# A change to a kernel

A Trainium2 kernel in raw Bass for eight cores. Each change is traced through the code before it is run; then its result is given, and at the end why.

## The inputs

From the reference program:

~~~python
kernel_name = 'mk_seq_postln_d1_jaxref_2048_37e4fd'
def setup_inputs(seed: int = 0):
    np.random.seed(seed)
    _w = jnp.asarray
    def _L0_attn_setup():
        import jax, jax.numpy as jnp
        import numpy as np
        D_MODEL = 2048
        HEADS = 16
        HEAD_DIM = D_MODEL // HEADS
        key = jax.random.key(seed)
        k1, k2, k3 = jax.random.split(key, 3)
        B, S = (1, 2048)
        x = jax.random.normal(k1, (B, S, D_MODEL), dtype=jnp.float32)
        Wqkv_w = jax.random.normal(k2, (D_MODEL + 2 * HEAD_DIM, D_MODEL), dtype=jnp.float32) * D_MODEL ** (-0.5)
        Wqkv_b = jnp.zeros((D_MODEL + 2 * HEAD_DIM,), dtype=jnp.float32)
        out_w = jax.random.normal(k3, (D_MODEL, D_MODEL), dtype=jnp.float32) * D_MODEL ** (-0.5)
        out_b = jnp.zeros((D_MODEL,), dtype=jnp.float32)
        return {'x': x, 'Wqkv_w': Wqkv_w, 'Wqkv_b': Wqkv_b, 'out_w': out_w, 'out_b': out_b}
    _L0_attn_in = _L0_attn_setup()
    def _L0_ffn_setup():
        import jax, jax.numpy as jnp
        import numpy as np
        N_HEAD = 16
        N_EMBD = 2048
        R = 8
        HEAD_DIM = N_EMBD // N_HEAD
        D_STD = HEAD_DIM - R
        THRESHOLD = 0.1
        B, T = (4, 1024)
        key = jax.random.key(seed)
        k1, k2, k3, k4, k5 = jax.random.split(key, 5)
        fused_dim = 2 * N_HEAD * D_STD + N_EMBD + 2 * N_HEAD * R
        x = jax.random.normal(k1, (B, T, N_EMBD), dtype=jnp.float32)
        Wa = jax.random.normal(k2, (N_EMBD, fused_dim), dtype=jnp.float32) * 0.02
        Wp = jax.random.normal(k3, (N_EMBD, N_EMBD), dtype=jnp.float32) * 0.02
        w_std = jax.random.uniform(k4, (N_HEAD,), dtype=jnp.float32, minval=0.3, maxval=0.7)
        w_rec = jax.random.uniform(k5, (N_HEAD,), dtype=jnp.float32)
        return {'x': x, 'Wa': Wa, 'Wp': Wp, 'w_std': w_std, 'w_rec': w_rec}
    _L0_ffn_in = _L0_ffn_setup()
    _d = {
        "L0_attn_x": _L0_attn_in["x"],
        "L0_attn_Wqkv_w": _L0_attn_in["Wqkv_w"],
        "L0_attn_Wqkv_b": _L0_attn_in["Wqkv_b"],
        "L0_attn_out_w": _L0_attn_in["out_w"],
        "L0_attn_out_b": _L0_attn_in["out_b"],
        "L0_ffn_Wa": _L0_ffn_in["Wa"],
        "L0_ffn_Wp": _L0_ffn_in["Wp"],
        "L0_ffn_w_std": _L0_ffn_in["w_std"],
        "L0_ffn_w_rec": _L0_ffn_in["w_rec"],
    }
    _x0 = _d["L0_attn_x"]
    _d["L0_attn_x"] = jax.random.normal(jax.random.fold_in(jax.random.key(seed), 1), (8, 2048, 2048), dtype=_x0.dtype)
    del _x0
    return _d
~~~

## The kernel

This version passes the check below. Parts that the changes do not touch are left out, as marked.

~~~python
import math
import contextlib
from collections import deque
import numpy as np
import concourse.bass as bass
import concourse.mybir as mybir
from concourse.bass_utils import run_bass_kernel_spmd
F32 = mybir.dt.float32
BF16 = mybir.dt.bfloat16
AF = mybir.ActivationFunctionType
ALU = mybir.AluOpType
AX = mybir.AxisListType
S = 2048
D = 2048
H = 16
NCH = D // 128
NJ = S // 128
NW = S // 512
# ... lines 19 to 24 left out
WS0 = B0 + 65536
WV0 = WS0 + 3 * 4096
X0 = WV0 + 8192
class Prog:
    def __init__(self, nc):
# ... lines 30 to 35 stand in the diff
    def do(self, eng, fn, waits=(), inc=None, inc_by=1):
        flat = []
        for t in waits:
            if t is None:
                continue
            if isinstance(t, list):
                flat.extend(x for x in t if x is not None)
# ... lines 43 to 45 left out
        if inc is not None:
            self.sem(inc)
            self.counts[inc] += inc_by
            tokv = (inc, self.counts[inc])
        self.items[eng].append((fn, flat, inc, inc_by))
        return tokv
    def pe(self, fn, waits=(), inc=True):
        return self.do("tensor", fn, waits=waits, inc="mm" if inc else None)
    def ve(self, fn, waits=()):
        return self.do("vector", fn, waits=waits, inc="ve")
    def ac(self, fn, waits=()):
        return self.do("scalar", fn, waits=waits, inc="ac")
    def gp(self, fn, waits=()):
        return self.do("gpsimd", fn, waits=waits, inc="gp")
    def dma(self, eng, sem, out_ap, in_ap, waits=(), **kw):
        def fn(e, out_ap=out_ap, in_ap=in_ap, kw=kw):
            return e.dma_start(out_ap, in_ap, **kw)
        return self.do(eng, fn, waits=waits, inc=sem, inc_by=16)
    def emit(self):
        nc = self.nc
        with contextlib.ExitStack() as es:
            handles = {n: es.enter_context(nc.semaphore(n)) for n in self.counts}
            with nc.Block() as block:
                for eng_name in ENGINES:
# ... lines 70 to 72 left out
                    def body(eng, items=items):
                        waited = {}
                        for fn, waits, inc, inc_by in items:
                            for (sname, val) in waits:
                                if waited.get(sname, 0) < val:
# ... lines 78 to 91 left out
STEPS = head_steps()
NST = len(STEPS)
WIN_END = [max(i for i, s in enumerate(STEPS) if s[0] == w) for w in range(NW)]
WIN_BEG = [min(i for i, s in enumerate(STEPS) if s[0] == w) for w in range(NW)]
def pieces(w, kind, chunk):
    if kind == "full":
        return [(chunk, 0, 0, 512), (chunk + 1, 0, 512, 512)]
    if kind == "a":
        return [(chunk, 0, 0, 512), (chunk + 1, 128, 512, 384)]
    return [(chunk, 256, 0, 256), (chunk + 1, 384, 256, 128)]
def build_program():
    nc = bass.Bass("TRN2", target_bir_lowering=False)
    x_d = nc.dram_tensor("x", [S, D], F32, kind="ExternalInput")
    xT_d = nc.dram_tensor("xT", [NW, 128, NCH, 512], F32, kind="ExternalInput")
# ... lines 106 to 122 stand in the diff
    cpos = [CONST0]
    def const(name, shape, dt):
        size = 4 if dt == F32 else 2
        for n in shape[1:]:
            size *= n
        off = cpos[0]
        cpos[0] += (size + 31) // 32 * 32
        assert cpos[0] <= A0
        return at(name, shape, dt, off)
    bqk = const("bqk_sb", [128, 18], F32)
    bqs = const("bqs", [128, H], F32)
    bv = const("bv_sb", [128, 128], F32)
    strip = const("strip", [128, 224], BF16)
    csel = const("csel_sb", [128, H], F32)
    wrecb = const("wrec_sb", [128, H], F32)
    colk = const("colk", [128, H], F32)
    colq = const("colq", [128, H], F32)
# ... lines 140 to 146 stand in the diff
    lnm = [const(f"lnm{i}", [128, 1], F32) for i in range(2)]
    lms = [const(f"lms{i}", [128, 1], F32) for i in range(2)]
    lvar = [const(f"lvar{i}", [128, 1], F32) for i in range(2)]
    lrec = [const(f"lrec{i}", [128, 1], F32) for i in range(2)]
    linv = [const(f"linv{i}", [128, 1], F32) for i in range(2)]
    bufA = at("bufA", [128, H * S], BF16, A0)
    bufB = at("bufB", [128, H * S], BF16, B0)
    ws = [at(f"ws{i}", [128, NCH * 128], BF16, WS0 + 4096 * i) for i in range(3)]
    wk1 = at("wk1", [128, NCH * 128], BF16, WV0)
    wv1 = at("wv1", [128, NCH * 128], BF16, WV0 + 4096)
    wv2 = at("wv2", [128, NCH * 256], BF16, WV0)
    def row(name, off, cols, dt):
        return at(name, [128, cols], dt, X0 + off)
    kT = row("kT", 0, S, BF16)
    v1 = row("v1", 4096, S, BF16)
    q1 = [row(f"q1_{i}", 8192 + 4096 * i, S, BF16) for i in range(2)]
    pt1 = [row(f"pt1_{i}", 16384 + 2048 * i, 1024, BF16) for i in range(4)]
    acc1 = row("acc1", 32768, 1024, F32)
    hi1 = row("hi1", 36864, 512, BF16)
    lo1 = row("lo1", 37888, 512, BF16)
    cf1 = [row(f"cf1_{i}", 38912 + 2048 * i, 512, F32) for i in range(5)]
    cf1.append(row("cf1_5", 55296, 512, F32))
    rb1 = [row(f"rb1_{i}", 49152 + 2048 * i, 512, F32) for i in range(2)]
    r41 = row("r41", 53248, 512, F32)
# ... lines 171 to 177 stand in the diff
    pt2 = [row(f"pt2_{i}", 28672 + 2048 * i, 1024, BF16) for i in range(4)]
    acc2 = row("acc2", 36864, 1024, F32)
    hi2 = row("hi2", 40960, 512, BF16)
    lo2 = row("lo2", 41984, 512, BF16)
    cf2 = [row(f"cf2_{i}", 43008 + 2048 * i, 512, F32) for i in range(5)]
    rb2 = [row("rb2", 53248, 512, F32)]
    r42 = row("r42", 55296, 512, F32)
# ... lines 185 to 188 left out
    pj = [ps("pj0", 512), ps("pj1", 512)]
    c_ps = ps("c_ps", 512)
    l_ps = ps("l_ps", 512)
    banks = [pj[0][:, :], pj[1][:, :], s_ps[0][:, 0:512], s_ps[0][:, 512:1024],
             s_ps[1][:, 0:512], s_ps[1][:, 512:1024], c_ps[:, :], l_ps[:, :]]
    bank_free = [None] * 8
    pj_free = [None, None]
    pj_turn = [0]
    def next_pj():
        b = pj_turn[0] % 2
        pj_turn[0] += 1
        return b
# ... lines 201 to 206 left out
    def load_x(w, parts):
        n = NCH // parts
        for i in range(parts):
            t = P.dma("gpsimd", f"xt{w}_{i}", xT3[:, i * n:(i + 1) * n, w * 512:(w + 1) * 512],
# ... lines 211 to 213 left out
    tok_wk = P.dma("gpsimd", "lwk", wk1[:, :], wq_d[16, :, :])
    load_x(0, 4)
    tok_wv = P.dma("gpsimd", "lwv", wv1[:, :], wq_d[17, :, :])
    ws_tok = [None] * 3
    ws_tok[0] = P.dma("gpsimd", "ws0", ws[0][:, :], wq_d[0, :, :])
    load_x(1, 2)
    load_x(2, 2)
# ... lines 221 to 226 stand in the diff
    t0 = P.ve(lambda v: v.tensor_scalar_max(csel[:, :], csel[:, :], 1e-8), waits=[tok_cs])
    tok_m01 = P.ve(lambda v: v.tensor_single_scalar(m01[:, :], wrecb[:, :], 0.1, ALU.is_gt),
                   waits=[tok_wr])
    tok_ck = P.ac(lambda s: s.activation(colk[:, :], csel[:, :], AF.Sqrt), waits=[t0])
    tok_cq = P.ac(lambda s: s.mul(colq[:, :], colk[:, :], ISQ), waits=[tok_ck])
    def gen_proj(lhs, rhs, waits_of, evac, free_after=None):
        b = next_pj()
        tok = None
        for c in range(NCH):
            wt = waits_of(c)
            if c == 0:
                wt = wt + [pj_free[b]]
            tok = P.pe(lambda t, c=c, b=b: t.matmul(pj[b][:, :], lhs(c), rhs(c),
                                                    start=(c == 0), stop=(c == NCH - 1)),
                       waits=wt, inc=(c == NCH - 1))
            if c == NCH - 1:
                pj_free[b] = evac(pj[b], tok)
                if free_after is not None:
                    free_after(tok)
            yield 1.0
    def run(gen):
        for _ in gen:
# ... lines 249 to 264 stand in the diff
            self.pt_pe = [None] * 4
            self.pt_ve = [None] * 4
            self.c_free = None
            self.cf_ok = {}
            self.cf_free = [None] * len(cf)
            self.hl_src_read = None
            self.hl_free = None
            self.hi_ok = None
            self.lo_ok = None
            self.fold_ok = None
            self.l_tok = {}
            self.r_tok, self.ro_tok = {}, {}
            self.rb_ok = {}
            self.rb_free = [None] * len(rb)
            self.norm_tok = {}
# ... lines 280 to 285 left out
        def feed(self, target):
            while self.used < target:
                cost = next(self.stream, None) if self.stream is not None else None
                if cost is None:
                    self.stream = None
                    cost = target - self.used
                self.used += cost
                while self.inserts and self.inserts[0][0] <= self.used:
                    self.inserts.popleft()[1]()
        def insert(self, after, fn):
# ... lines 296 to 324 stand in the diff
            if i == 0:
                self.shift(h)
            sp = s_ps[g % 2]
            q, k = self.qbuf(h), self.kbuf(h)
            pcs = pieces(w, kind, chunk)
            def mm(t):
                last = None
                for (c, q0, o, n) in pcs:
                    last = t.matmul(sp[:, o:o + n], k[:, c * 128:(c + 1) * 128],
                                    q[:, w * 512 + q0:w * 512 + q0 + n], start=True, stop=True)
                return last
            self.s_tok[g] = P.pe(mm, waits=[self.q_ok[(h, w)], self.k_ok[(h, chunk // 4)],
                                            self.exp_tok.get(g - 2)] +
                                 ([bank_free[2 + 2 * (g % 2)], bank_free[3 + 2 * (g % 2)]]
# ... lines 339 to 344 left out
            self.exp_tok[g] = P.ac(lambda s: s.activation(pt[:, 0:n], sp[:, 0:n], AF.Exp,
                                                          bias=mbias[h % 2][:, :]),
                                   waits=[self.s_tok[g], self.mb_ok[h], self.pt_pe[b],
                                          self.pt_ve[b]] + (self.first_pt if g < 4 else []))
            ok = self.exp_tok[g]
            if kind != "full":
                step = pcs[1][2]
                blk = pt[:, 0:2 * step].rearrange("p (b n) -> p b n", b=2)[:, :, 0:128]
                ok = P.gp(lambda g_: g_.affine_select(
                    out=blk, in_=blk, pattern=[[0, 2], [1, 128]], compare_op=ALU.is_ge,
                    fill=0.0, base=0, channel_multiplier=-1), waits=[ok])
            self.p_ok[g] = ok
            self.sums(g)
        def sums(self, g):
            h, i = g // NST, g % NST
            w, kind, chunk = STEPS[i]
# ... lines 361 to 364 left out
            if w == 0:
# ... lines 366 to 370 left out
                else:
                    t1 = P.ve(lambda v: v.tensor_add(acc[:, 768:1024], acc[:, 768:1024],
                                                     pt[:, 0:256]), waits=[ok, self.acc_ok])
# ... lines 374 to 386 left out
            elif kind == "full":
                t = P.ve(lambda v: v.tensor_add(acc[:, :], acc[:, :], pt[:, :]),
                         waits=[ok, self.acc_ok])
            elif kind == "a":
                P.ve(lambda v: v.tensor_add(acc[:, 0:512], acc[:, 0:512], pt[:, 0:512]),
                     waits=[ok, self.acc_ok])
                t = P.ve(lambda v: v.tensor_add(acc[:, 640:1024], acc[:, 640:1024],
                                                pt[:, 512:896]))
            else:
                P.ve(lambda v: v.tensor_add(acc[:, 256:512], acc[:, 256:512], pt[:, 0:256]),
                     waits=[ok, self.acc_ok])
                t = P.ve(lambda v: v.tensor_add(acc[:, 896:1024], acc[:, 896:1024],
                                                pt[:, 256:384]))
            self.acc_ok = t
            self.pt_ve[g % 4] = t
            if i == WIN_END[w]:
                if w > 0:
                    t = P.ve(lambda v: v.tensor_add(acc[:, 0:512], acc[:, 0:512],
                                                    acc[:, 512:1024]), waits=[t])
                self.fold_ok = t
        def split_hi(self, w):
            src = self.acc[:, 512:1024] if w == 0 else self.acc[:, 0:512]
            self.hi_ok = P.ac(lambda s: s.copy(self.hi[:, :], src),
                              waits=[self.fold_ok, self.hl_free])
        def split_lo(self, w):
            src = self.acc[:, 512:1024] if w == 0 else self.acc[:, 0:512]
            self.lo_ok = P.ve(lambda v: v.tensor_sub(self.lo[:, :], src, self.hi[:, :]),
                              waits=[self.hi_ok, self.fold_ok, self.hl_free])
# ... lines 415 to 447 stand in the diff
            pt = self.pt[g % 4]
            pcs = pieces(w, kind, chunk)
            beg, end = i == WIN_BEG[w], i == WIN_END[w]
            def mm(t):
                last = None
                for n_, (c, q0, o, n) in enumerate(pcs):
                    last = t.matmul(c_ps[:, q0:q0 + n], self.vbuf(h)[:, c * 128:(c + 1) * 128],
                                    pt[:, o:o + n], start=(beg and n_ == 0),
                                    stop=(end and n_ == 1))
                return last
            t = P.pe(mm, waits=[self.p_ok[g], self.v_ok[(h, chunk)], self.v_ok[(h, chunk + 1)]] +
                     ([self.c_free, bank_free[6]] if beg else []))
# ... lines 460 to 468 stand in the diff
            h, i = g // NST, g % NST
# ... lines 470 to 481 stand in the diff
            for g in range(n):
                h, i = g // NST, g % NST
                if g + 1 < n:
                    self.scores(g + 1)
                if i in WIN_END:
                    self.split_hi(WIN_END.index(i))
                self.side(g)
                self.feed(target(h, i))
                self.values(g)
                if i in self.L_AT:
# ... lines 492 to 507 stand in the diff
        ws_tok[n % 3] = P.dma("gpsimd", f"ws{n % 3}", ws[n % 3][:, :], src, waits=[tok_free])
    def q1_group(h, w):
        wt = ws[h % 3]
        lw = ws_tok[h % 3]
        def evac(b, tok):
            at1.q_ok[(h, w)] = P.ac(lambda s: s.activation(
                q1[h % 2][:, w * 512:(w + 1) * 512], b[:, :], AF.Identity,
                bias=bqs[:, h:h + 1], scale=ISQ),
                waits=[tok, tok_bqs, at1.s_done.get((h - 2, w))])
            return at1.q_ok[(h, w)]
        def after(tok):
            if w == NW - 1 and h + 3 < H:
                load_ws(h + 3, wq_d[h + 3, :, :], tok)
            if w == NW - 1 and h == H - 1:
                at1.proj_end = tok
        return gen_proj(lambda c: wt[:, c * 128:(c + 1) * 128], lambda c: xt(c, w),
                        lambda c: [lw, tok_x[(w, c)]], evac, after)
    def k1_group(w):
        def evac(b, tok):
            t = P.ac(lambda s: s.activation(kT[:, w * 512:(w + 1) * 512], b[:, :], AF.Identity,
                                            bias=bqk[:, 16:17]), waits=[tok] + tok_small)
# ... lines 529 to 533 left out
    def v1_group(w):
        b = next_pj()
        t = None
        for j in range(4):
            def mm(te, j=j):
                last = None
                for c in range(NCH):
                    s0 = c * S + w * 512 + j * 128
                    last = te.matmul(pj[b][:, j * 128:(j + 1) * 128], bufB[:, s0:s0 + 128],
                                     wv1[:, c * 128:(c + 1) * 128],
                                     start=(c == 0), stop=(c == NCH - 1))
                return last
            t = P.pe(mm, waits=[tok_wv, tok_x[(w, NCH - 1)], pj_free[b]])
        o = 4 * w * 128
        t = P.ve(lambda v: v.tensor_add(
            v1[:, o:o + 512].rearrange("p (j f) -> p j f", j=4),
            pj[b][:, :].rearrange("p (j f) -> p j f", j=4),
            bv[:, :].unsqueeze(1).broadcast_to([128, 4, 128])), waits=[t] + tok_small)
        for j in range(4):
# ... lines 553 to 564 stand in the diff
        for h in range(1, H):
            for w in range(2 if h == 1 else 0, NW):
# ... lines 567 to 581 stand in the diff
        state = {"zrel": [None] * 4, "sq": None}
        def next_bank():
            b = turn[0] % 8
            turn[0] += 1
            return b
        def heads(b, j, ew, hs, waits, inc):
            def mm(t):
                last = None
                for h in hs:
                    last = t.matmul(banks[b], ctx[:, h * S + j * 128:h * S + (j + 1) * 128],
                                    wbuf[:, (ew * H + h) * 512:(ew * H + h + 1) * 512],
                                    start=(h == 0), stop=(h == H - 1))
                return last
            return P.pe(mm, waits=waits, inc=inc)
        def load_z(j, waits):
            ztok[j % 4] = P.dma("sync", f"zl{j % 4}", zs[j % 4][:, :],
                                resid[j * 128:(j + 1) * 128, :], waits=waits)
        def add_bias(j):
            if bias_tok is not None:
                z = zs[j % 4]
                ztok[j % 4] = P.gp(lambda g: g.tensor_add(z[:, :], z[:, :], bo[:, :]),
                                   waits=[ztok[j % 4], bias_tok])
        def evict(b, j, ew, tok):
# ... lines 605 to 607 left out
            t = P.ve(lambda v: v.scalar_tensor_tensor(zc, banks[b], 1.0, zc, op0=ALU.mult,
                                                      op1=ALU.add, accum_out=cs[:, ew:ew + 1]),
                     waits=[tok, ztok[j % 4]])
# ... lines 611 to 619 left out
        def layernorm(j):
            e = j % 2
            z = zs[j % 4]
            cs, cq = cols(j)
            a = P.ve(lambda v: v.reduce_sum(lsum[e][:, :], cs[:, :], axis=AX.X),
                     waits=[state[("stt", j)]])
            a = P.ve(lambda v: v.tensor_scalar_mul(lnm[e][:, :], lsum[e][:, :], -1.0 / D),
                     waits=[a])
            a = P.ve(lambda v: v.tensor_scalar(lms[e][:, :], lnm[e][:, :], lnm[e][:, :], EPS,
                                               op0=ALU.mult, op1=ALU.subtract), waits=[a])
            q = P.ve(lambda v: v.reduce_sum(lsq[e][:, :], cq[:, :], axis=AX.X),
                     waits=[state[("sq", j)]])
            a = P.ve(lambda v: v.scalar_tensor_tensor(lvar[e][:, :], lsq[e][:, :], 1.0 / D,
                                                      lms[e][:, :], op0=ALU.mult,
                                                      op1=ALU.subtract), waits=[a, q])
            a = P.ve(lambda v: v.reciprocal(lrec[e][:, :], lvar[e][:, :]), waits=[a])
            a = P.ac(lambda s: s.activation(linv[e][:, :], lrec[e][:, :], AF.Sqrt), waits=[a])
# ... lines 637 to 644 stand in the diff
                for j in range(4):
                    heads(bs[j], j, 0, range(H - 1),
# ... lines 647 to 656 stand in the diff
                for j in range(4):
                    evict(bs[j], j, 0, ts[j])
            else:
                for j in range(4):
                    t = heads(bs[j], j, ew, range(H), [w_tok[ew], bank_free[bs[j]]], True)
                    evict(bs[j], j, ew, t)
                    if ew == 3:
                        state[("pe", j)] = t
        for j in range(4):
            state["pe"] = state[("pe", j)]
            layernorm(j)
            if j + 4 < NJ:
                load_z(j + 4, state["zrel"][j])
                add_bias(j + 4)
        for j in range(4, NJ):
            for ew in range(4):
                b = next_bank()
                t = heads(b, j, ew, range(H), [bank_free[b]], True)
                evict(b, j, ew, t)
                state["pe"] = t
            layernorm(j)
            if j + 4 < NJ:
                load_z(j + 4, state["zrel"][j % 4])
                add_bias(j + 4)
# ... lines 681 to 701 stand in the diff
        jb = j % 2
        tok_store = P.dma("sync", f"st{j % 4}", x2_d[j * 128:(j + 1) * 128, :], z[:, :],
                          waits=[tok])
        tok_bf = P.ac(lambda s: s.copy(x2bf[jb][:, :], z[:, :]),
                      waits=[tok, st1["tp"][jb]])
        st1["tp"][jb] = P.dma(
            "sync", f"tp{jb}",
            bufA[:, :].rearrange("p (c s) -> p c s", c=NCH)[:, :, j * 128:(j + 1) * 128],
            x2bf[jb][:, :].rearrange("p (c f) -> p c f", c=NCH),
# ... lines 711 to 722 stand in the diff
    def slot(h, which):
        return (2 * h + which) % 3
    blend_ok = {}
    def blend(h):
# ... lines 727 to 729 left out
        a = P.ve(lambda v: v.tensor_sub(lt, kt, qt),
                 waits=[ws_tok[slot(h, 0)], ws_tok[slot(h, 1)], tok_m01, blend_ok.get(h - 1)])
        a = P.ve(lambda v: v.tensor_scalar_mul(lt, lt, m01[:, h:h + 1]), waits=[a])
        P.ve(lambda v: v.tensor_add(qt, qt, lt), waits=[a])
        blend_ok[h] = P.ve(lambda v: v.tensor_sub(kt, kt, lt), waits=[a])
    def x2_waits(w):
        return [x2t_ok[4 * w + j] for j in range(4)]
    zguard = {("q", 0): zrel1[0], ("k", 0): zrel1[0], ("k", 1): zrel1[2], ("q", 1): zrel1[3]}
    vguard = [zrel1[1], zrel1[1] + zrel1[2], zrel1[2]]
    def qk2_group(h, w, kind):
# ... lines 740 to 743 left out
        def evac(b, tok):
            prev = at2.s_done.get((h - 2, w if kind == "q" else NW - 1))
            t = P.ac(lambda s: s.activation(buf[:, w * 512:(w + 1) * 512], b[:, :], AF.Copy,
                                            scale=col[:, h:h + 1]),
                     waits=[tok, tok_cq, prev] + zguard[(kind, h % 2)])
# ... lines 749 to 762 left out
    def v2_pair(g, t0):
        b = next_pj()
        tok = None
        for n in range(2 * NCH):
            tt, c = n // NCH, n % NCH
            s0 = c * S + (t0 + tt) * 128
            wt = [tok_wv2[0], x2t_ok[t0 + tt]] + ([pj_free[b]] if n == 0 else [])
            tok = P.pe(lambda t, tt=tt, c=c, s0=s0: t.matmul(
                pj[b][:, tt * 256:(tt + 1) * 256], bufA[:, s0:s0 + 128],
                wv2[:, c * 256:(c + 1) * 256], start=(c == 0), stop=(c == NCH - 1)),
                waits=wt, inc=(n == 2 * NCH - 1))
            if n == 2 * NCH - 1:
                for i in range(2):
                    h = 2 * g + i
                    src = pj[b][:, :].rearrange("p (t f) -> p t f", t=2)[:, :, i * 128:(i + 1) * 128]
                    dst = v2[h % 3][:, t0 * 128:(t0 + 2) * 128].rearrange("p (t f) -> p t f", t=2)
                    te = P.ve(lambda v, src=src, dst=dst: v.tensor_copy(dst, src),
                              waits=[tok, at2.pv_done.get(h - 3)] + vguard[h % 3])
                    at2.v_ok[(h, t0)] = te
                    at2.v_ok[(h, t0 + 1)] = te
                pj_free[b] = te
                if t0 == NJ - 2 and g + 1 < H // 2:
                    tok_wv2[0] = P.dma("gpsimd", "lwk", wv2[:, :], wv_d[g + 1, :, :], waits=[tok])
            yield 0.5
    blend(0)
    for w in range(3):
        run(qk2_group(0, w, "q"))
    for w in range(3):
        run(qk2_group(0, w, "k"))
    for t in range(0, 12, 2):
        run(v2_pair(0, t))
    run(qk2_group(0, 3, "q"))
# ... lines 795 to 802 stand in the diff
            for kind in ("q", "k"):
# ... lines 804 to 811 stand in the diff
                        yield u
    at2.stream = stream2()
    def begin2(h):
        return 384.0 * (h // 2) + (128.0 if h % 2 else 0.0)
    def lead2(h):
        return 36.0 if h % 2 else 0.0
    def target2(h, i):
        a = begin2(h) + lead2(h)
# ... lines 820 to 827 stand in the diff
        bank_free[4 + i] = at2.exp_tok[n1 - 1]
    bank_free[6] = at2.c_free
    ztok[0] = ztok[1] = ztok[2] = ztok[3] = None
    stored = [None] * 4
    def finish2(j, z, tok):
# ... lines 833 to 839 stand in the diff
    P.emit()
    root.close()
    return nc
_NC_CACHE = None
def kernel(L0_attn_x, L0_attn_Wqkv_w, L0_attn_Wqkv_b, L0_attn_out_w, L0_attn_out_b,
           L0_ffn_Wa, L0_ffn_Wp, L0_ffn_w_std, L0_ffn_w_rec):
    global _NC_CACHE
    if _NC_CACHE is None:
        _NC_CACHE = build_program()
    nc = _NC_CACHE
    f = np.float32
    x = np.ascontiguousarray(np.asarray(L0_attn_x, dtype=f))
    wqkv = np.asarray(L0_attn_Wqkv_w, dtype=f)
    bqkv = np.asarray(L0_attn_Wqkv_b, dtype=f)
    wout = np.asarray(L0_attn_out_w, dtype=f)
    wa = np.asarray(L0_ffn_Wa, dtype=f)
    wp = np.asarray(L0_ffn_Wp, dtype=f)
    wstd = np.asarray(L0_ffn_w_std, dtype=f)
    wrec = np.asarray(L0_ffn_w_rec, dtype=f)
    def chunked(a):
        n = a.shape[1]
        return np.ascontiguousarray(
            a.reshape(NCH, 128, n).transpose(1, 0, 2)).reshape(128, NCH * n)
    wqT = wqkv.T
    woT = wout.T
    nstd = H * 120
    heads = []
    for h in range(H):
        q = np.concatenate([wa[:, h * 120:(h + 1) * 120],
                            wa[:, 5888 + h * 8:5888 + (h + 1) * 8]], axis=1)
        k = np.concatenate([wa[:, nstd + h * 120:nstd + (h + 1) * 120],
                            wa[:, 6016 + h * 8:6016 + (h + 1) * 8]], axis=1)
        heads.append(np.stack([chunked(q), chunked(k)]))
    base = {
# ... lines 874 to 886 stand in the diff
    }
    in_maps = []
    for b in range(8):
        m = dict(base)
        m["x"] = np.ascontiguousarray(x[b])
        m["xT"] = np.ascontiguousarray(
            x[b].T.reshape(NCH, 128, NW, 512).transpose(2, 1, 0, 3))
        in_maps.append(m)
    res = run_bass_kernel_spmd(nc, in_maps, core_ids=list(range(8)))
    out = np.stack([res.results[b]["out"] for b in range(8)], axis=0).astype(np.float32)
    return out
~~~

## The check

Each version is built for the chip and then run in the instruction-level simulator with its race detector on. The run must end, and the outputs must be finite and agree with the reference within bounds. A version can fail by a data race, a semaphore race, a deadlock, NaN or inf, wrong values, a read of memory that it has not written, or a refusal by the build. The simulator fills memory that was never written with NaN and refuses most reads of bytes that still belong to an earlier tile.

## Change 1, to the kernel above

~~~diff
--- before.py
+++ after.py
@@ -30,6 +30,8 @@
         self.nc = nc
         self.items = {e: [] for e in ENGINES}
         self.counts = {}
+    def tok(self, name):
+        return (name, self.counts[name])
     def sem(self, name):
         self.counts.setdefault(name, 0)
         return name
@@ -106,17 +108,16 @@
     wq_d = nc.dram_tensor("wq", [18, 128, NCH * 128], F32, kind="ExternalInput")
     bqk_d = nc.dram_tensor("bqk", [128, 18], F32, kind="ExternalInput")
     bv_d = nc.dram_tensor("bv", [128, 128], F32, kind="ExternalInput")
-    wo_d = nc.dram_tensor("wo", [4, 128, H * 512], F32, kind="ExternalInput")
+    wo_d = nc.dram_tensor("wo", [4, H, 128, 512], F32, kind="ExternalInput")
     bo_d = nc.dram_tensor("bo", [128, D], F32, kind="ExternalInput")
     wqk_d = nc.dram_tensor("wqk", [H, 2, 128, NCH * 128], F32, kind="ExternalInput")
     wv_d = nc.dram_tensor("wv", [H // 2, 128, NCH * 256], F32, kind="ExternalInput")
-    wp_d = nc.dram_tensor("wp", [4, 128, H * 512], F32, kind="ExternalInput")
+    wp_d = nc.dram_tensor("wp", [4, H, 128, 512], F32, kind="ExternalInput")
     csel_d = nc.dram_tensor("csel", [128, H], F32, kind="ExternalInput")
     wrec_d = nc.dram_tensor("wrecb", [128, H], F32, kind="ExternalInput")
     out_d = nc.dram_tensor("out", [S, D], F32, kind="ExternalOutput")
     x2_d = nc.dram_tensor("x2_res", [S, D], F32, kind="Internal")
     rr_d = nc.dram_tensor("rr_res", [2 * H, NW, 512], F32, kind="Internal")
-    mx_d = nc.dram_tensor("mx_res", [2 * H, 128], F32, kind="Internal")
     P = Prog(nc)
     def at(name, shape, dt, off):
         return nc.alloc_sbuf_tensor_at(name, shape, dt, offset=off)
@@ -140,7 +141,7 @@
     m01 = const("m01", [128, H], F32)
     ltmp = const("ltmp", [128, NCH * 8], F32)
     mhat = [const(f"mhat{i}", [128, 1], F32) for i in range(2)]
-    mrow = const("mrow", [128, 128], F32)
+    identf = const("identf", [128, 128], F32)
     mbias = [const(f"mbias{i}", [128, 1], F32) for i in range(2)]
     lsum = [const(f"lsum{i}", [128, 1], F32) for i in range(2)]
     lsq = [const(f"lsq{i}", [128, 1], F32) for i in range(2)]
@@ -171,7 +172,7 @@
     zs = [row(f"z{i}", 8192 * i, D, F32) for i in range(4)]
     x2bf = [row(f"x2bf{i}", 32768 + 4096 * i, D, BF16) for i in range(2)]
     sqs = row("sqs", 40960, 512, F32)
-    bo = row("bo_sb", 43008, D, F32)
+    bo = at("bo_sb", [128, D], F32, WV0)
     k2 = [row("k2_0", 0, S, BF16), row("k2_1", 20480, S, BF16)]
     q2 = [row("q2_0", 4096, S, BF16), row("q2_1", 24576, S, BF16)]
     v2 = [row(f"v2_{i}", 8192 + 4096 * i, S, BF16) for i in range(3)]
@@ -221,6 +222,10 @@
     load_x(3, 2)
     for i in (1, 2):
         ws_tok[i] = P.dma("gpsimd", f"ws{i}", ws[i][:, :], wq_d[i, :, :])
+    t0 = P.gp(lambda g: g.memset(identf[:, :], 0.0))
+    tok_ident = P.gp(lambda g: g.affine_select(
+        out=identf[:, :], in_=identf[:, :], pattern=[[-1, 128]], compare_op=ALU.not_equal,
+        fill=1.0, base=0, channel_multiplier=1), waits=[t0])
     t0 = P.ve(lambda v: v.memset(strip[:, :], 0.0))
     tok_strip = P.ve(lambda v: v.memset(strip[:, 96:128], 1.0), waits=[t0])
     tok_bqs = P.ve(lambda v: v.tensor_scalar_mul(bqs[:, :], bqk[:, 0:H], ISQ), waits=tok_small)
@@ -249,16 +254,18 @@
             pass
     class Att:
         def __init__(self, tag, row0, kbuf, qbuf, vbuf, ctx, pt, acc, hi, lo, cf, rb, r4,
-                     bc_at, norm_at, rb_tail):
+                     bc_at, norm_at, norm_at_last, rb_last, cf_last):
             self.tag, self.row0 = tag, row0
-            self.bc_at, self.norm_at, self.rb_tail = bc_at, norm_at, rb_tail
+            self.bc_at, self.norm_at, self.norm_at_last = bc_at, norm_at, norm_at_last
+            self.rb_last, self.cf_last = rb_last + [r4], cf_last
+            self.rb_last_free, self.cf_last_free = [], []
             self.kbuf, self.qbuf, self.vbuf, self.ctx = kbuf, qbuf, vbuf, ctx
             self.pt, self.acc, self.hi, self.lo = pt, acc, hi, lo
             self.cf, self.rb, self.r4 = cf, rb, r4
             self.k_ok, self.q_ok, self.v_ok = {}, {}, {}
             self.s_done = {}
             self.pv_done = {}
-            self.mb_ok, self.mh_out, self.mh_in = {}, {}, {}
+            self.mb_ok, self.mh_ok = {}, {}
             self.s_tok = {}
             self.exp_tok = {}
             self.p_ok = {}
@@ -296,29 +303,28 @@
             self.inserts.append((self.used + after, fn))
             self.inserts = deque(sorted(self.inserts, key=lambda e: e[0]))
         def stats(self, h):
-            b = next_pj()
+            b = pj_turn[0] % 2
             q, k = self.qbuf(h), self.kbuf(h)
             e = h % 2
             tm = P.pe(lambda t: t.matmul(pj[b][:, 0:S // 8], q[:, 0:S:16], k[:, 0:S:8],
                                          start=True, stop=True),
                       waits=[self.q_ok[(h, w)] for w in range(NW)] +
                             [self.k_ok[(h, w)] for w in range(NW)] + [pj_free[b]])
-            tr = P.ve(lambda v: v.reduce_max(mhat[e][:, :], pj[b][:, 0:S // 8], axis=AX.X),
-                      waits=[tm, self.mh_out.get(h - 2)])
-            pj_free[b] = tr
-            r = self.row0 + h
-            self.mh_out[h] = P.dma("sync", f"{self.tag}mo{e}", mx_d[r:r + 1, :], mhat[e][:, :],
-                                   waits=[tr])
-            self.mh_in[h] = P.dma("sync", "mi", mrow[:, :],
-                                  mx_d[r:r + 1, :].broadcast_to([128, 128]),
-                                  waits=[self.mh_out[h], self.mb_ok.get(h - 1)])
+            self.mh_ok[h] = P.ve(lambda v: v.reduce_max(mhat[e][:, :], pj[b][:, 0:S // 8],
+                                                        axis=AX.X), waits=[tm])
+            pj_free[b] = self.mh_ok[h]
         def shift(self, h):
             if h in self.mb_ok:
                 return
+            b = pj_turn[0] % 2
             e = h % 2
-            self.mb_ok[h] = P.ve(lambda v: v.reduce_max(mbias[e][:, :], mrow[:, :], axis=AX.X,
-                                                        negate=True),
-                                 waits=[self.mh_in[h], self.exp_tok.get((h - 1) * NST - 1)])
+            tm = P.pe(lambda t: t.matmul(pj[b][:, 0:128], mhat[e][:, :].broadcast_to([128, 128]),
+                                         identf[:, :], start=True, stop=True),
+                      waits=[self.mh_ok[h], tok_ident, pj_free[b]])
+            self.mb_ok[h] = P.ve(lambda v: v.reduce_max(mbias[e][:, :], pj[b][:, 0:128],
+                                                        axis=AX.X, negate=True),
+                                 waits=[tm, self.exp_tok.get((h - 1) * NST - 1)])
+            pj_free[b] = self.mb_ok[h]
         def scores(self, g):
             h, i = g // NST, g % NST
             w, kind, chunk = STEPS[i]
@@ -415,33 +421,58 @@
             self.hl_src_read = self.lo_ok
         def lsum(self, h, w):
             band = strip[:, 96 - 32 * w:224 - 32 * w]
+            end = NW - 1 if h < H - 1 else NW - 2
             def mm(t):
                 t.matmul(l_ps[:, :], band, self.hi[:, :], start=(w == 0), stop=False)
-                return t.matmul(l_ps[:, :], band, self.lo[:, :], start=False, stop=(w == NW - 1))
+                return t.matmul(l_ps[:, :], band, self.lo[:, :], start=False, stop=(w == end))
             self.l_tok[h] = P.pe(mm, waits=[self.hi_ok, self.lo_ok, tok_strip] +
                                  ([self.r_tok.get(h - 1), bank_free[7]] if w == 0 else []))
             self.hl_free = self.l_tok[h]
         def recip(self, h):
-            self.r_tok[h] = P.ve(lambda v: v.reciprocal(self.r4[:, :], l_ps[:, :]),
+            n = 128 if h < H - 1 else 96
+            self.r_tok[h] = P.ve(lambda v: v.reciprocal(self.r4[0:n, :], l_ps[0:n, :]),
                                  waits=[self.l_tok[h], self.ro_tok.get(h - 1)])
-            self.ro_tok[h] = P.dma("sync", f"{self.tag}ro", rr_d[self.row0 + h, :, :],
-                                   self.r4[0:128:32, :], waits=[self.r_tok[h]])
-        def bcast(self, h, w, rb=None):
+            self.ro_tok[h] = P.dma("sync", f"{self.tag}ro", rr_d[self.row0 + h, 0:n // 32, :],
+                                   self.r4[0:n:32, :], waits=[self.r_tok[h]])
+        def rbuf(self, h, w):
+            if h == H - 1:
+                return self.rb_last[w], None
             n = (h * NW + w) % len(self.rb)
-            rb = rb or self.rb[n]
+            return self.rb[n], n
+        def cbuf(self, h, w):
+            if h == H - 1 and self.cf_last is not None:
+                return self.cf_last[w], None
+            n = (h * NW + w) % len(self.cf)
+            return self.cf[n], n
+        def bcast(self, h, w):
+            rb, n = self.rbuf(h, w)
+            free = self.rb_free[n] if n is not None else self.rb_last_free
             self.rb_ok[(h, w)] = P.dma("sync", f"{self.tag}bc{w}", rb[:, :],
                                        rr_d[self.row0 + h, w:w + 1, :].broadcast_to([128, 512]),
-                                       waits=[self.ro_tok[h], self.rb_free[n]])
-        def norm(self, h, w, rb=None):
-            n = (h * NW + w) % len(self.rb)
-            m = (h * NW + w) % len(self.cf)
-            rb = rb or self.rb[n]
+                                       waits=[self.ro_tok[h], free])
+        def norm(self, h, w):
+            rb, n = self.rbuf(h, w)
+            cf, m = self.cbuf(h, w)
             t = P.ve(lambda v: v.tensor_mul(self.ctx[:, h * S + w * 512:h * S + (w + 1) * 512],
-                                            self.cf[m][:, :], rb[:, :]),
+                                            cf[:, :], rb[:, :]),
                      waits=[self.rb_ok[(h, w)], self.cf_ok[(h, w)]] + self.ctx_guard)
-            self.rb_free[n] = t
-            self.cf_free[m] = t
+            if n is not None:
+                self.rb_free[n] = t
+            if m is not None:
+                self.cf_free[m] = t
             self.norm_tok[(h, w)] = t
+        def tail(self):
+            h, w = H - 1, NW - 1
+            ones = strip[:, 96:97].broadcast_to([128, 128])
+            def mm(t):
+                t.matmul(l_ps[:, :], ones, self.hi[:, :], start=True, stop=False)
+                return t.matmul(l_ps[:, :], ones, self.lo[:, :], start=False, stop=True)
+            t = P.pe(mm, waits=[self.hi_ok, self.lo_ok, self.r_tok[h]])
+            for i in range(NW - 1):
+                self.norm(h, i)
+            self.rb_ok[(h, w)] = P.ve(lambda v: v.reciprocal(self.r4[:, :], l_ps[:, :]),
+                                      waits=[t, self.ro_tok[h]])
+            self.norm(h, w)
         def values(self, g):
             h, i = g // NST, g % NST
             w, kind, chunk = STEPS[i]
@@ -460,9 +491,10 @@
             self.pt_pe[g % 4] = t
             self.pv_done[h] = t
             if end:
-                m = (h * NW + w) % len(self.cf)
-                self.c_free = P.ac(lambda s: s.copy(self.cf[m][:, :], c_ps[:, :]),
-                                   waits=[t, self.cf_free[m]])
+                cf, m = self.cbuf(h, w)
+                self.c_free = P.ac(lambda s: s.copy(cf[:, :], c_ps[:, :]),
+                                   waits=[t, self.cf_free[m] if m is not None else
+                                          self.cf_last_free])
                 self.cf_ok[(h, w)] = self.c_free
         L_AT = {4: 0, 6: 1, 12: 2}
         def side(self, g):
@@ -470,12 +502,18 @@
             if i in WIN_END:
                 self.split_lo(WIN_END.index(i))
             if h > 0:
+                norm_at = self.norm_at if h < H - 1 else self.norm_at_last
                 if i == 1:
                     self.recip(h - 1)
-                if i in self.norm_at:
-                    self.norm(h - 1, self.norm_at[i])
+                if i in norm_at:
+                    self.norm(h - 1, norm_at[i])
                 if i in self.bc_at:
                     self.bcast(h - 1, self.bc_at[i])
+            if h == H - 1:
+                if i == 14:
+                    self.recip(h)
+                    for w in range(NW - 1):
+                        self.bcast(h, w)
         def run(self, target):
             n = H * NST
             self.scores(0)
@@ -492,16 +530,10 @@
                     self.lsum(h, self.L_AT[i])
                 if i == 0 and h > 0:
                     self.lsum(h - 1, 3)
-        def tail(self):
-            self.lsum(H - 1, 3)
-            self.recip(H - 1)
-            for w in range(NW):
-                self.bcast(H - 1, w, self.rb_tail[w])
-            for w in range(NW):
-                self.norm(H - 1, w, self.rb_tail[w])
     at1 = Att("a1", 0, lambda h: kT, lambda h: q1[h % 2], lambda h: v1, bufA, pt1, acc1, hi1,
               lo1, cf1, rb1, r41, {3: 0, 4: 1, 6: 2, 7: 3}, {6: 0, 7: 1, 9: 2, 10: 3},
-              rb1 + [row("rt1_0", 32768, 512, F32), row("rt1_1", 34816, 512, F32)])
+              {6: 0, 8: 1, 10: 2, 12: 3},
+              [row(f"rl1_{i}", 24576 + 2048 * i, 512, F32) for i in range(3)], None)
     def xt(c, w):
         return bufB[:, c * S + w * 512:c * S + (w + 1) * 512]
     def load_ws(n, src, tok_free):
@@ -553,12 +585,15 @@
             for h in range(H):
                 at1.v_ok[(h, 4 * w + j)] = t
         pj_free[b] = t
+    kv_end = [None]
     for w in range(NW):
         run(k1_group(w))
         v1_group(w)
         run(q1_group(0, w))
+    kv_end[0] = P.tok("mm")
     at1.stats(0)
     run(q1_group(1, 0))
+    at1.shift(0)
     run(q1_group(1, 1))
     at1.used = 32.0
     def stream1():
@@ -567,15 +602,15 @@
                 for u in q1_group(h, w):
                     yield u
                 if w == NW - 1:
-                    at1.insert(8.0, lambda h=h: at1.stats(h))
-                    at1.insert(30.0, lambda h=h: at1.shift(h))
+                    at1.insert(7.0, lambda h=h: at1.stats(h))
+                    at1.insert(11.5, lambda h=h: at1.shift(h))
                     yield 0.0
     at1.stream = stream1()
     LEAD1 = 36.0
     def target1(h, i):
         return 64.0 * h + LEAD1 + 64.0 * (i + 1) / NST
     ztok = [None] * 4
-    ztok[3] = P.dma("sync", "zl3", zs[3][:, :], x_d[3 * 128:4 * 128, :])
+    tok_bo = P.dma("sync", "bo", bo[:, :], bo_d[:, :], waits=[kv_end[0], at1.v_ok[(0, NJ - 1)]])
     at1.run(target1)
     def outproj(att, ctx, wbuf, w_tok, resid, first_z, zfree, bias_tok, finish):
         turn = [0]
@@ -637,8 +672,6 @@
             a = P.ve(lambda v: v.tensor_scalar(z[:, :], z[:, :], lnm[e][:, :], linv[e][:, :],
                                                op0=ALU.add, op1=ALU.mult), waits=[a])
             state["zrel"][j % 4] = finish(j, z, a)
-        for j in first_z:
-            load_z(j, zfree)
         for ew in range(4):
             bs = [next_bank() for _ in range(4)]
             if ew == 0:
@@ -647,10 +680,10 @@
                           [att.norm_tok[(H - 2, NW - 1)], w_tok[0], bank_free[bs[j]]], False)
                     if j == 0:
                         att.tail()
-                        bank_free[7] = att.r_tok[H - 1]
-                        if bias_tok is not None:
-                            bias_tok = bias_tok()
-                        for jj in (3, 0, 1, 2):
+                        for jj in first_z:
+                            load_z(jj, zfree + [att.norm_tok[(H - 1, NW - 2)]])
+                        bank_free[7] = att.rb_ok[(H - 1, NW - 1)]
+                        for jj in range(4):
                             add_bias(jj)
                 ts = [heads(bs[j], j, 0, [H - 1], [att.norm_tok[(H - 1, NW - 1)]], True)
                       for j in range(4)]
@@ -681,21 +714,18 @@
         return state["zrel"], state["pe"]
     zsum4 = [const(f"zs4_{i}", [128, 4], F32) for i in range(4)]
     zsq4 = [const(f"zq4_{i}", [128, 4], F32) for i in range(4)]
-    wo_tok = [P.dma("gpsimd", f"big{ew}", bufB[:, ew * H * 512:(ew + 1) * H * 512],
-                    wo_d[ew, :, :], waits=[at1.proj_end]) for ew in range(4)]
+    wo_tok = [P.dma("gpsimd", f"big{ew}",
+                    bufB[:, ew * H * 512:(ew + 1) * H * 512].rearrange("p (h e) -> p h e", h=H),
+                    wo_d[ew, :, :, :].rearrange("h p e -> p h e"), waits=[at1.proj_end]) for ew in range(4)]
     load_ws(0, wqk_d[0, 0, :, :], at1.proj_end)
     load_ws(1, wqk_d[0, 1, :, :], at1.proj_end)
     load_ws(2, wqk_d[1, 0, :, :], at1.proj_end)
-    tok_wv2 = [P.dma("gpsimd", "lwk", wv2[:, :], wv_d[0, :, :], waits=[at1.proj_end])]
     n1 = H * NST
     for i in (0, 1):
         bank_free[i] = pj_free[i]
         bank_free[2 + i] = at1.exp_tok[n1 - 2]
         bank_free[4 + i] = at1.exp_tok[n1 - 1]
     bank_free[6] = at1.c_free
-    def load_bo():
-        return P.dma("sync", "bo", bo[:, :], bo_d[:, :],
-                     waits=[at1.norm_tok[(H - 1, w)] for w in range(NW)])
     x2t_ok = [None] * NJ
     st1 = {"bf": [None, None], "tp": [None, None]}
     def finish1(j, z, tok):
@@ -711,12 +741,14 @@
             waits=[tok_bf], transpose=True)
         x2t_ok[j] = st1["tp"][jb]
         return [tok_store, tok_bf]
-    zrel1, c1_end = outproj(at1, bufA, bufB, wo_tok, x_d, [0, 1, 2],
-                            [at1.pv_done[H - 1], at1.acc_ok], load_bo, finish1)
+    zrel1, c1_end = outproj(at1, bufA, bufB, wo_tok, x_d, range(4),
+                            [at1.pv_done[H - 1], at1.acc_ok], tok_bo, finish1)
+    tok_wv2 = [P.dma("gpsimd", "lwk", wv2[:, :], wv_d[0, :, :], waits=[P.tok("gp")])]
     at2 = Att("a2", H, lambda h: k2[h % 2], lambda h: q2[h % 2], lambda h: v2[h % 3], bufB, pt2,
               acc2, hi2, lo2, cf2, rb2, r42, {3: 0, 5: 1, 7: 2, 9: 3}, {5: 0, 7: 1, 9: 2, 11: 3},
-              rb2 + [row("rt2_0", 36864, 512, F32), row("rt2_1", 38912, 512, F32),
-                     row("rt2_2", 40960, 512, F32)])
+              {6: 0, 8: 1, 10: 2, 12: 3},
+              [row(f"rl2_{i}", 2048 * i, 512, F32) for i in range(3)],
+              [row(f"cl2_{i}", 12288 + 2048 * i, 512, F32) for i in range(4)])
     at2.ctx_guard = [c1_end]
     at2.first_pt = zrel1[0] + zrel1[1] + zrel1[2] + zrel1[3]
     pj_free[0], pj_free[1] = bank_free[0], bank_free[1]
@@ -795,8 +827,9 @@
     run(qk2_group(0, 3, "k"))
     at2.inserts.clear()
     at2.stats(0)
-    for t in range(12, NJ, 2):
-        run(v2_pair(0, t))
+    run(v2_pair(0, 12))
+    at2.shift(0)
+    run(v2_pair(0, 14))
     blend(1)
     def stream2():
         for h in range(1, H):
@@ -804,8 +837,8 @@
                 for w in range(NW):
                     for u in qk2_group(h, w, kind):
                         yield u
-            at2.insert(8.0, lambda h=h: at2.stats(h))
-            at2.insert(32.0, lambda h=h: at2.shift(h))
+            at2.insert(7.0, lambda h=h: at2.stats(h))
+            at2.insert(11.5, lambda h=h: at2.shift(h))
             if h % 2 == 0:
                 for t in range(0, NJ, 2):
                     for u in v2_pair(h // 2, t):
@@ -820,8 +853,9 @@
         b = begin2(h + 1) + lead2(h + 1)
         return a + (b - a) * (i + 1) / NST
     at2.run(target2)
-    wp_tok = [P.dma("gpsimd", f"big{ew}", bufA[:, ew * H * 512:(ew + 1) * H * 512],
-                    wp_d[ew, :, :], waits=[at2.proj_end]) for ew in range(4)]
+    wp_tok = [P.dma("gpsimd", f"big{ew}",
+                    bufA[:, ew * H * 512:(ew + 1) * H * 512].rearrange("p (h e) -> p h e", h=H),
+                    wp_d[ew, :, :, :].rearrange("h p e -> p h e"), waits=[at2.proj_end]) for ew in range(4)]
     for i in (0, 1):
         bank_free[i] = pj_free[i]
         bank_free[2 + i] = at2.exp_tok[n1 - 2]
@@ -833,7 +867,7 @@
         stored[j % 4] = P.dma("sync", f"st{j % 4}", out_d[j * 128:(j + 1) * 128, :], z[:, :],
                               waits=[tok])
         return [stored[j % 4]]
-    outproj(at2, bufB, bufA, wp_tok, x2_d, [0, 1, 2, 3],
+    outproj(at2, bufB, bufA, wp_tok, x2_d, range(4),
             [at2.pv_done[H - 1], at2.acc_ok], None, finish2)
     P.do("sync", lambda e: None, waits=stored)
     P.do("gpsimd", lambda e: None, waits=stored)
@@ -874,13 +908,13 @@
         "wq": np.stack([chunked(wqT[:, e * 128:(e + 1) * 128]) for e in range(18)]),
         "bqk": np.ascontiguousarray(bqkv.reshape(18, 128).T),
         "bv": np.ascontiguousarray(np.broadcast_to(bqkv[17 * 128:18 * 128][None, :], (128, 128))),
-        "wo": np.stack([chunked(woT[:, e * 512:(e + 1) * 512]) for e in range(4)]),
+        "wo": np.ascontiguousarray(woT.reshape(H, 128, 4, 512).transpose(2, 0, 1, 3)),
         "bo": np.ascontiguousarray(
             np.broadcast_to(np.asarray(L0_attn_out_b, dtype=f)[None, :], (128, D))),
         "wqk": np.stack(heads),
         "wv": np.stack([chunked(wa[:, 3840 + g * 256:3840 + (g + 1) * 256])
                         for g in range(H // 2)]),
-        "wp": np.stack([chunked(wp[:, e * 512:(e + 1) * 512]) for e in range(4)]),
+        "wp": np.ascontiguousarray(wp.reshape(H, 128, 4, 512).transpose(2, 0, 1, 3)),
         "csel": np.concatenate([np.broadcast_to(wstd[None, :], (120, H)),
                                 np.broadcast_to(wrec[None, :], (8, H))], axis=0).copy(),
         "wrecb": np.ascontiguousarray(np.broadcast_to(wrec[None, :], (128, H))),
~~~

### Trace

1. Hunks in order.
- `tok(name)`: returns the current count of a semaphore.
- `wo`/`wp` DRAM shapes become [4, H, 128, 512]; `mx_d` is gone.
- `mrow` becomes `identf`, the same [128,128] F32.
- `bo` moves from X0+43008 to WV0 (8192 B, over wk1/wv1/wv2).
- `identf` is built on GpSimd.
- `Att`: new `norm_at_last`, `rb_last`, `cf_last`.
- `stats`/`shift`: the cross-partition max goes through PE into pj, without taking a turn.
- `lsum`, `recip`, `rbuf`, `cbuf`, `bcast`, `norm`, `tail`: the last head gets its own buffers, and its window 3 is finished in `tail`.
- `side`: another norm timetable when h == 15, plus an early recip at i == 14.
- at1/at2 arguments: rl1 at 24576.., rl2 at 0.., cl2 at 12288...
- `tok_bo` is issued early; z loads move after `tail`; the wv2 load moves after outproj; insert offsets become 7.0 and 11.5.
- Host layouts of wo and wp.

2. Host layout. `woT.reshape(H,128,4,512).transpose(2,0,1,3)` gives [ew,h,p,e]. The DMA views it as "p h e" into bufB columns (ew*H+h)*512, which `heads` reads as `wbuf[:, (ew*H+h)*512...]`. Both sides are [128,16,512], and the SBUF side keeps partitions in dim 0. Closed. `wp` is identical.

3. `identf`. Memset 0, then affine_select with p - n not_equal 0 keeps 0 and fills 1.0 on the diagonal, with `waits=[t0]` between. The shift matmul computes sum_k mhat[k]*ident[k,n] = mhat[n] on every output row. Its moving operand is 128 fp32 columns, inside one bank. `reduce_max(..., negate=True)` gives -max. Correct.

4. Do stats and shift clobber an open projection group? `b = pj_turn[0] % 2` is the bank the next group will take; a suspended generator holds the other one. Both matmuls wait on `pj_free[b]`, and each reduction sets it again. The next `gen_proj` takes it in `wt + [pj_free[b]]`. Closed.

5. Is `exp_tok.get((h-1)*NST-1)` already recorded at the earlier shift? at1: shift(h) runs at used 64h+11.5, while attention h-1 spans 64(h-1)+36 to 64h+36, so head h-2 is fully emitted. at2, h=2: its q/k groups end at 256, so shift is at 267.5; attention 1 spans 164 to 384, so head 0 is emitted. h=3: 523.5 lies in attention 2 (384 to 548). Closed. mhat[e] is rewritten for h+2 only after a PE token later than shift(h)'s matmul, and the Trainium skill's TensorE page says matmuls complete in program order.

6. `bo` at WV0. 128x2048 F32 is 8192 B, ending exactly at X0. The DMA waits on `kv_end[0]` (every PE use of wk1 and wv1) and v_ok. Later, wv2 waits on `P.tok("gp")`, whose last increment is add_bias(15), the final reader of `bo`. Ordered.

7. The early recip of head 15. lsum(15,2) is at i=12 with `end` = 2, so it closes the group. Bands 0..2 fill rows 0..95, and recip reads 96 rows at i=14. `tail` restarts l_ps after `r_tok[h]`, and rewrites r4 after `ro_tok[h]`. `rb_last_free` is a list, which `do` flattens. Sound.

8. Norm timetable when h == 15, working on head 14. at1 has `rb1` with two slots, n = (56+w) % 2: w=0→0, w=1→1, w=2→0, w=3→1. In `side` the norm comes before the bcast at the same i. The passing table is bc {3:0,4:1,6:2,7:3} with norm {6:0,7:1,9:2,10:3}: at i=7 norm(1) is emitted, then bcast(3) takes its token. That works for heads 0..13.

9. With `norm_at_last` = {6:0,8:1,10:2,12:3} by hand:
- i=3: bcast(14,0) into slot 0. i=4: bcast(14,1) into slot 1.
- i=6: norm(14,0), then bcast(14,2) into slot 0 with a fresh `rb_free[0]`.
- i=7: bcast(14,3) into slot 1. `rb_free[1]` still holds the token of norm(13,3), because norm(14,1) is emitted only at i=8.

Does another wait order it? bcast(14,3) waits only on `[self.ro_tok[h], free]`; ro_tok[14] precedes all of these bcasts. Earlier sync items, such as bcast(14,2), wait on norm(14,0), not norm(14,1). norm(14,1) waits on `rb_ok[(14,1)]`, on semaphore a1bc1, not on a1bc3. So the DMA write of rb1_1 and the VectorE read by norm(14,1) have nothing between them. The two bcast writes are also unordered with each other: the Trainium skill's DMA page gives no completion order within a queue.

10. at2 has one slot, `rb2`. bc {3:0,5:1,7:2,9:3} against the same last table: at i=5 bcast(14,1) overwrites the slot before norm(14,0) at i=6. Its token is norm(13,3)'s. The same fault again, and each later window repeats it.

11. Last-head buffers. rl1 (24576..30720) lies inside z3, otherwise unused in phase 1; z3 loads after norm(15,2), its last reader. rl2 (0..6144) covers k2_0 and q2_0, last read by head 14 on PE before l_tok[15]; ordered. cl2 (12288..20480) covers v2_1 and v2_2; the ACT copies wait on head 15 PE tokens, after heads 13 and 14. Ordered.

12. z loads against cl2. z2 spans 16384..24576 and cl2_3 spans 18432..20480. `load_z(jj, zfree + [att.norm_tok[(H - 1, NW - 2)]])` waits on pv_done, acc_ok and norm(15,2). norm(15,3) reads cl2_3 after that norm, and the ACT copy writing cl2_3 is not in the waits either. In phase 2 the z2 DMA is unordered with both: another race. In at1, window 3 uses cf1_3 at 45056, outside all z, so phase 1 is clean here.

13. Forecast. The first fault met is the slot reuse of rb1 in head 15 of the first attention (step 9), present in the wait graph whatever the schedule; rb2 and the cl2_3/z2 overlap follow later. The overwritten factors could also give wrong values at the end, but the race detector should meet the unordered DMA write and VectorE read first. A data race is expected.

Verdict before the run: it fails with a data race (chance of passing: 3 in 100).

### Result

The version failed with a data race.

~~~text
RaceCondition: Single-core race (core 0)
WRITE(rb1_1_98) without proper synchronization with prior op WRITE(rb1_1_98) that updates a1bc1 to 240, but this WRITE only waited on a1bc1 >= 224. Both are SDMA packets (numbered per (queue, engine) ring, over the whole run, in the order their producers registered them): prior is packets on HWDGE queue of SP (qSPDynamicHW) engines 0,1,2,3,4,5,6,7,8,9,10,11,12,13,14,15 (#77 on engine 0); current is packets on HWDGE queue of SP (qSPDynamicHW) engines 0,1,2,3,4,5,6,7,8,9,10,11,12,13,14,15 (#79 on engine 0): same ring (engine 0), but no packet from #77 up to (not including) #79 carries DMB or WB, [cut]
Prior Instruction I-19933 :  SP DMACopy out=[dt.float32@rb1_1_98_set:[[512, 128], [1, 512]]] in=[dt.float32@rr_res_set+29184:[[0, 128], [1, 512]]] queue=qSPDynamicHW mode=Copy oob_is_err=True cce_op=AluOpType.bypass single_packet=False ant_dge_precooked=True  update:S[a1bc1]+=16
Current Instruction I-19936 :  SP DMACopy out=[dt.float32@rb1_1_98_set:[[512, 128], [1, 512]]] in=[dt.float32@rr_res_set+30208:[[0, 128], [1, 512]]] queue=qSPDynamicHW mode=Copy oob_is_err=True cce_op=AluOpType.bypass single_packet=False ant_dge_precooked=True  update:S[a1bc3]+=16
~~~

## Trying a fix

Step 9 found this: I-19933 is bcast(14,1), raising a1bc1 to 240, and I-19936 is bcast(14,3) into rb1_1, ordered only to 224. Each slot's norm must precede its next broadcast, also in rb2 (step 10). Step 12's z2 load needs norm(15,3).

~~~diff
--- before.py
+++ after.py
@@ -533,5 +533,5 @@
     at1 = Att("a1", 0, lambda h: kT, lambda h: q1[h % 2], lambda h: v1, bufA, pt1, acc1, hi1,
               lo1, cf1, rb1, r41, {3: 0, 4: 1, 6: 2, 7: 3}, {6: 0, 7: 1, 9: 2, 10: 3},
-              {6: 0, 8: 1, 10: 2, 12: 3},
+              {6: 0, 7: 1, 10: 2, 12: 3},
               [row(f"rl1_{i}", 24576 + 2048 * i, 512, F32) for i in range(3)], None)
     def xt(c, w):
@@ -682,5 +682,5 @@
                         att.tail()
                         for jj in first_z:
-                            load_z(jj, zfree + [att.norm_tok[(H - 1, NW - 2)]])
+                            load_z(jj, zfree + [att.norm_tok[(H - 1, NW - 1)]])
                         bank_free[7] = att.rb_ok[(H - 1, NW - 1)]
                         for jj in range(4):
@@ -747,5 +747,5 @@
     at2 = Att("a2", H, lambda h: k2[h % 2], lambda h: q2[h % 2], lambda h: v2[h % 3], bufB, pt2,
               acc2, hi2, lo2, cf2, rb2, r42, {3: 0, 5: 1, 7: 2, 9: 3}, {5: 0, 7: 1, 9: 2, 11: 3},
-              {6: 0, 8: 1, 10: 2, 12: 3},
+              {5: 0, 7: 1, 9: 2, 12: 3},
               [row(f"rl2_{i}", 2048 * i, 512, F32) for i in range(3)],
               [row(f"cl2_{i}", 12288 + 2048 * i, 512, F32) for i in range(4)])
~~~

In both attentions every slot's norm is now emitted before the broadcast that refills it, so the refill takes the fresh token. All norms of head 14 still precede recip(15) at step 14. The z loads wait for norm(15,3), which depends on no z load, so no deadlock arises. The remaining risk is a fault hidden behind the first one, in the last-head buffers or the reused bo and wv2 space; the traced waits appear to order those. Chance of passing: 85 in 100.

The patched version passed the check.

The run confirms that the slot reuse no longer stops the program. The patch cures the fault in `rb1_1` and, by the code, in `rb2`; it was not run on a chip. It gives up part of the later norm timetable. The new z wait also delays the z loads behind `norm(15,3)`, which phase 1 and the z0, z1 and z3 loads of phase 2 do not need. No run tested that hunk or the at2 timetable alone.

## Why change 1 failed

A refill of a rotating slot is ordered by the token stored when it is built, so the slot's last reader must be built first unless another wait orders the refill. Before the change, head 14 used the same timetable as the others, with `norm` ahead of `bcast` at the same i. The rule comes from the code's waits and the Trainium skill's DMA page: DMAs on one queue are not ordered in their writes. A chip could multiply by another window's factors (not run).

The trace in hindsight. Step 9 decided it: `rb_free[1]` was stale at i=7, which left both the write pair and the later read unordered. Step 13 expected the detector to meet the DMA write and the VectorE read first; the message names instead the two writes, which step 9 had also found unordered.

Step 10's same fault in `rb2` and step 12's overlap of `cl2_3` (18432 to 20480) with z2 (16384 to 24576) follow from the code, but the failing run stopped before either. The patched version has neither: its at2 timetable builds each norm before the next fill of the one slot, and the z loads wait for `norm(15,3)`, the reader of `cl2_3`.

Step 5's figures for at2 rest on `used` starting at 0, set in left-out lines.

To carry over. When a change delays the reads of a rotating buffer for one special head, replay the fills for that head slot by slot, and check that each fill is built after the read whose token it must wait for, or that another wait orders it.
